# A change to a kernel

A Trainium2 kernel in raw Bass. Each change is traced through the code before it is run; then its result is given, and at the end why.

## The inputs

From the reference program:

~~~python
kernel_name = 'mk_flamingo_gated_d4_seqx_r8_5ed4c8'
~~~

The reference program's inputs, by name, type and shape:

~~~text
x: float32 [16, 128, 256]
ctx_2048: float32 [16, 128, 256]
g_xattn: float32 [4]
g_ffn: float32 [4]
L0_xattn_time_decay: float32 [256]
L0_xattn_time_first: float32 [256]
L0_ffn_input2: float32 [256, 256]
L0_ffn_scale: float32 []
L0_ffn_scale1: float32 []
L1_xattn_Wh: float32 [2, 128, 128]
L1_xattn_wg_w: float32 [256, 256]
L1_xattn_wo_w: float32 [256, 256]
L1_xattn_gn_gamma: float32 [256]
L1_xattn_gn_beta: float32 [256]
L1_ffn_gate_w: float32 [256, 32]
L1_ffn_wg: float32 [32, 256, 96]
L1_ffn_wu: float32 [32, 256, 96]
L1_ffn_wd: float32 [32, 96, 256]
L1_ffn_sg: float32 [256, 192]
L1_ffn_su: float32 [256, 192]
L1_ffn_sd: float32 [192, 256]
L2_ffn_gate_w: float32 [704, 256]
L2_ffn_up_w: float32 [704, 256]
L2_ffn_down_w: float32 [256, 704]
L2_ffn_gate_s: float32 [704]
L2_ffn_up_s: float32 [704]
L2_ffn_down_s: float32 [256]
L3_ffn_gate_w: float32 [1024, 256]
L3_ffn_gate_b: float32 [1024]
L3_ffn_val_w: float32 [1024, 256]
L3_ffn_val_b: float32 [1024]
L3_ffn_out_w: float32 [256, 1024]
L3_ffn_out_b: float32 [256]
~~~

## The kernel

This version passes the check below. Parts that the changes do not touch are left out, as marked.

~~~python
from contextlib import ExitStack
import concourse.bass as bass
from concourse import mybir
B, T, C = 16, 128, 256
P = 128
CH = C // P
GB = 4
NG = B // GB
W = GB * T
EPS = 1e-5
GN_EPS = 1e-3
F32 = mybir.dt.float32
# ... lines 13 to 17 left out
AX = mybir.AxisListType
class Steps:
    def __init__(self, eng, sem, base=0, guard=None):
        self.eng, self.sem, self.base, self.guard, self.n = eng, sem, base, guard, 0
    def on(self, ins):
        self.n += 1
        ins.then_inc(self.sem, 1)
    def __call__(self, ins):
        self.on(ins)
        self.eng.wait_ge(self.sem, self.base + self.n)
        if self.guard:
            self.eng.sem_inc(self.guard, 1)
class Phase:
    def __init__(self, nc, ctx, name):
        self.nc, self.ctx, self.name = nc, ctx, name
# ... lines 33 to 42 left out
    def sem(self, name):
        s = self.ctx.enter_context(self.nc.semaphore(f"{self.name}_{name}"))
        self.sems.append(s.num)
        return s
    def sb(self, name, shape, dt=F32):
        return self.ctx.enter_context(self.nc.sbuf_tensor(f"{self.name}_{name}", shape, dt))
# ... lines 49 to 52 left out
    def __init__(self, ph, stats, eps, scale=1.0):
# ... lines 54 to 59 left out
        step = Steps(dve, self.chain)
# ... lines 61 to 81 left out
def load_phase(nc, ctx, a, g):
    ph = Phase(nc, ctx, "load")
    loaded = ph.sem("loaded")
# ... lines 85 to 88 left out
    with nc.Block() as block:
        @block.sync
        def _(sp):
            sp.dma_start(g.x[:], a["x"].rearrange("b t c -> t b c")).then_inc(loaded, 16)
            sp.dma_start(gates_in[:], a["gates"]).then_inc(loaded, 16)
            sp.dma_start(g.ident[:], a["ident"]).then_inc(loaded, 16)
            sp.wait_ge(loaded, 48)
        @block.scalar
        def _(act):
            act.wait_ge(loaded, 48)
            nc.scalar.activation(g.gates[:], gates_in[:], ACT.Tanh).then_inc(tanh_done, 1)
        @block.vector
        def _(dve):
            dve.wait_ge(loaded, 48)
            nc.vector.tensor_copy(g.ident_bf[:], g.ident[:]).then_inc(bf_done, 1)
# ... lines 104 to 106 left out
def wkv_phase(nc, ctx, a, g):
    ph = Phase(nc, ctx, "wkv")
# ... lines 109 to 119 left out
    sb = ph.sb("sb", [P, 2, CH, W])
# ... lines 121 to 141 left out
    with nc.Block() as block:
# ... lines 143 to 174 left out
        def _(dve):
# ... lines 176 to 180 left out
            nc.vector.tensor_tensor(ch[:, 4], decay_in[:, 1], ch[:, 2], ALU.subtract).then_inc(ch_ready, 1)
# ... lines 182 to 231 left out
def fp8_phase(nc, ctx, a, g):
    ph = Phase(nc, ctx, "fp8")
# ... lines 234 to 244 left out
    psq = [ph.ps(f"q{i}", [P, CH, W], BF16) for i in range(2)]
# ... lines 246 to 261 left out
    with nc.Block() as block:
# ... lines 263 to 293 left out
        def _(act):
            with act.Fori(0, NG // 2) as j:
                for k in range(2):
                    act.wait_ge(qt_made, 2 * j + k + 1)
                    nc.scalar.copy(qt[:, k], psq[k][:]).then_inc(qt_ready, 1)
# ... lines 299 to 316 left out
RH = 2
def retention_scores_phase(nc, ctx, a, g):
    ph = Phase(nc, ctx, "scores")
# ... lines 320 to 344 left out
    v_ready = ph.sem("v_ready")
    w_ready = ph.sem("w_ready")
    s_made = ph.sem("s_made")
    chain = ph.sem("chain")
    c_dram = a["ctx_t"].rearrange("h p (n w) -> n p h w", w=W)
    with nc.Block() as block:
# ... lines 351 to 362 left out
        def _(dve):
            norm.on_vector(nc, dve)
            with dve.Fori(0, NG) as n:
# ... lines 366 to 370 left out
                nc.vector.tensor_copy(g.v[:, bass.ds(n * GB, GB)].rearrange("p b c -> p (b c)"),
                                      ps_b[:].rearrange("p a b -> p (a b)")).then_inc(v_ready, 1)
            dve.wait_ge(s_made, NG)
# ... lines 374 to 378 left out
            dve.wait_ge(v_ready, NG)
        @block.scalar
        def _(act):
            with act.Fori(0, NG) as n:
                act.wait_ge(xt_made, n + 1)
                nc.scalar.copy(xt[:], ps_a[:]).then_inc(xt_ready, 1)
                act.wait_ge(q_made, n + 1)
                nc.scalar.copy(qt[:], ps_b[:]).then_inc(q_ready, 1)
# ... lines 387 to 391 left out
        def _(pe):
            pe.wait_ge(w_loaded, 48)
            def group(j, k, first, last):
# ... lines 395 to 408 left out
                if not (first is True):
                    pe.wait_ge(v_ready, n)
# ... lines 411 to 426 left out
                ins.then_inc(s_made, 1)
# ... lines 428 to 437 left out
def retention_out_phase(nc, ctx, a, g):
    ph = Phase(nc, ctx, "ret")
# ... lines 440 to 447 left out
    pso = [ph.ps(f"o{i}", [P, RH, GB, P]) for i in range(2)]
# ... lines 449 to 462 left out
    with nc.Block() as block:
# ... lines 464 to 469 left out
        def _(act):
            with act.Fori(0, NG // 2) as j:
                for k in range(2):
                    act.wait_ge(o_made, 2 * j + k + 1)
                    dst = o[:, bass.ds((2 * j + k) * GB, GB)].rearrange("p b (h c) -> p h b c", h=RH)
                    nc.scalar.copy(dst, pso[k][:]).then_inc(o_ready, 1)
            with act.Fori(0, NG // 2) as j:
                for k in range(2):
                    act.wait_ge(yt_made, 2 * j + k + 1)
                    nc.scalar.copy(yt[:, k], pso[k][:].rearrange("p h b c -> p h (b c)")).then_inc(yt_ready, 1)
# ... lines 480 to 535 left out
    ph = Phase(nc, ctx, "keep")
    g.v = ph.sb("v", [P, B, C])
    g.w = ph.sb("w", [P, B, C])
    g.at = ph.sb("at", [P, RH, T])
# ... lines 540 to 547 left out
def split_norm(nc, ctx, a, g, name, router):
    ph = Phase(nc, ctx, name)
# ... lines 550 to 558 left out
    if router:
# ... lines 560 to 571 left out
        passed = ph.sem("passed")
# ... lines 573 to 579 left out
    with nc.Block() as block:
# ... lines 581 to 585 left out
        def _(dve):
# ... lines 587 to 594 left out
            with dve.Fori(0, NG // 2) as j:
# ... lines 596 to 599 left out
                if router:
                    step = Steps(dve, chain, per * j)
                    for k in range(2):
                        dve.wait_ge(scores_ready, 2 * j + k + 1)
                        for i in range(GB):
                            dve.sem_inc(passed, 1)
# ... lines 606 to 610 left out
                        for i in range(GB):
                            dve.sem_inc(passed, 1)
# ... lines 613 to 619 left out
                        nc.vector.tensor_tensor(parts[:, k, :, NE + 1:2 * NE + 1], comb[:], comb_high[:],
                                                ALU.subtract).then_inc(parts_ready, 1)
        @block.scalar
        def _(act):
            with act.Fori(0, NG // 2) as j:
                for k in range(2):
                    n = 2 * j + k
                    act.wait_ge(xt_made, n + 1)
                    nc.scalar.copy(xt[:, k], psx[k][:]).then_inc(xt_ready, 1)
                    act.wait_ge(xt_ready, n + 1)
                    nc.scalar.copy(g.xh[:, :, bass.ds(n * W, W)], xt[:, k]).then_inc(high_ready, 1)
                if router:
# ... lines 632 to 635 left out
                    for k in range(2):
                        n = 2 * j + k
                        act.wait_ge(comb_made, n + 1)
                        nc.scalar.copy(g.cbt[:, bass.ds(n * W, W)], psc[k][0:CR, :]).then_inc(comb_ready, 1)
# ... lines 640 to 643 left out
        def _(pool):
            with pool.Fori(0, NG // 2) as j:
                for k in range(2):
                    n = 2 * j + k
                    pool.wait_ge(high_ready, n + 1)
                    for h in range(CH):
                        nc.gpsimd.tensor_tensor(g.xl[:, h, bass.ds(n * W, W)], xt[:, k, h],
                                                g.xh[:, h, bass.ds(n * W, W)], ALU.subtract).then_inc(low_ready, 1)
# ... lines 652 to 678 left out
def gated_ffn(nc, ctx, a, g, name, groups, weights, gate, combine=None, scales=None):
    ph = Phase(nc, ctx, name)
# ... lines 681 to 683 left out
    low = [ph.sb(f"low{i}", [P, most, 3 * C], F32R) for i in range(min(2, len(groups)))]
# ... lines 685 to 692 left out
    loaded = ph.sem("loaded")
# ... lines 694 to 721 left out
    with nc.Block() as block:
# ... lines 723 to 737 left out
        def split_high(act, grp):
            n = groups[grp]
            act.wait_ge(loaded, 16 * (grp + 1))
            if grp >= 2:
                act.wait_ge(down_done, 1 + counts[grp - 1])
            nc.scalar.copy(high[grp % 2][:, 0:n], raw[:, 0:n]).then_inc(high_ready, 1)
        def split_low(pool, grp):
# ... lines 745 to 748 left out
            nc.gpsimd.tensor_tensor(low[grp % 2][:, 0:n], raw[:, 0:n], high[grp % 2][:, 0:n], ALU.subtract).then_inc(
                low_ready, 1)
        @block.scalar
        def _(act):
            split_high(act, 0)
            for grp, n in enumerate(groups):
                if grp + 1 < len(groups):
                    split_high(act, grp + 1)
                with act.Fori(0, CHUNKS) as c:
                    for t in range(n):
# ... lines 759 to 765 left out
                        nc.scalar.copy(hid_h[:, t % 3], hid[:, t % 2]).then_inc(hid_h_ready, 1)
        @block.gpsimd
        def _(pool):
            split_low(pool, 0)
            for grp, n in enumerate(groups):
                if grp + 1 < len(groups):
                    split_low(pool, grp + 1)
                with pool.Fori(0, CHUNKS) as c:
                    for t in range(n):
                        idx = counts[grp] + n * c + t
                        pool.wait_ge(hid_h_ready, idx + 1)
                        nc.gpsimd.tensor_tensor(hid_l[:, t % 3], hid[:, t % 2], hid_h[:, t % 3],
                                                ALU.subtract).then_inc(hid_l_ready, 1)
        @block.vector
        def _(dve):
            nc.vector.engine_nop().then_inc(prod_ready, 1)
            nc.vector.engine_nop().then_inc(x_done, 1)
            nc.vector.engine_nop().then_inc(hid_l_ready, 1)
# ... lines 784 to 788 left out
            for grp, n in enumerate(groups):
# ... lines 790 to 793 left out
                with dve.Fori(0, CHUNKS) as c:
                    for t in range(n):
# ... lines 796 to 804 left out
                        else:
# ... lines 806 to 808 left out
                            nc.vector.engine_nop().then_inc(prod_ready, 1)
# ... lines 810 to 812 left out
                    if scales:
                        wide = down[:].rearrange("p (o c) -> p o c", o=1).to_broadcast([P, GB, C])
                        nc.vector.tensor_tensor(scaled[:], ys, wide, ALU.mult).then_inc(chain, 1)
                        dve.wait_ge(chain, CHUNKS * grp + c + 1)
                        nc.vector.tensor_tensor(xs, scaled[:], xs, ALU.add).then_inc(x_done, 1)
                    else:
                        nc.vector.scalar_tensor_tensor(xs, ys, g.gates[:, gate:gate + 1], xs, ALU.mult,
                                                       ALU.add).then_inc(x_done, 1)
            dve.wait_ge(x_done, 1 + CHUNKS * len(groups))
            with dve.Fori(0, B) as b:
# ... lines 823 to 825 left out
        def _(pe):
            pe.sem_inc(down_done, 1)
            for grp, n in enumerate(groups):
                wh, wl = high[grp % 2], low[grp % 2]
# ... lines 830 to 832 left out
                def up(c, t):
# ... lines 834 to 842 left out
                    for dst, off in ((psg[t % 2], 0), (psu[t % 2], C)):
                        m = 0
                        for h in range(CH):
                            at = slice(off + h * P, off + (h + 1) * P)
                            for wt, xt in ((wh, g.xh), (wl, g.xh), (wh, g.xl)):
                                ins = nc.tensor.matmul(dst[:], wt[:, t, at], xt[:, h, cols], start=(m == 0),
# ... lines 849 to 855 left out
                def down_product(c, t):
# ... lines 857 to 860 left out
                    for i in range(GB):
                        at = slice(i * T, (i + 1) * T)
                        for m, (ht, wt) in enumerate(((hid_h, wh), (hid_h, wl), (hid_l, wh))):
                            ins = nc.tensor.matmul(psy[:, i * C:(i + 1) * C], ht[:, t % 3, at], wt[:, t, 2 * C:3 * C],
# ... lines 865 to 867 left out
                with pe.Fori(0, CHUNKS) as c:
# ... lines 869 to 874 left out
    ph = Phase(nc, ctx, "exp")
# ... lines 876 to 881 left out
        gated_ffn(nc, inner, a, g, "moe", [6, 6, 6, 4, 4], "moe_w", 5, combine="moe_sel")
def swiglu_phase(nc, ctx, a, g):
    ph = Phase(nc, ctx, "swi")
    g.xh = ph.sb("xh", [P, CH, TOK], F32R)
    g.xl = ph.sb("xl", [P, CH, TOK], F32R)
    with ExitStack() as inner:
        split_norm(nc, inner, a, g, "swi_norm", False)
    with ExitStack() as inner:
        gated_ffn(nc, inner, a, g, "ffn", [6], "swi_w", 6, scales=("swi_unit", "swi_down"))
HT = 8
BLK = 32
NBLK = P // BLK
# ... lines 894 to 902 stand in the diff
def pipeline(eng, first, last, count, behind, ahead, body):
    lo = behind + (behind + first) % 2
    rounds = (count - ahead - lo) // 2
    for b in range(first, lo):
        body(b, b % 2)
    with eng.Fori(0, rounds) as j:
        for i in range(2):
            body(2 * j + (lo + i), (lo + i) % 2)
    for b in range(lo + 2 * rounds, last + 1):
        body(b, b % 2)
def within(b):
    return not isinstance(b, int) or 0 <= b < B
def channel_attention_phase(nc, ctx, a, g):
    ph = Phase(nc, ctx, "ca")
    norm = Norm(ph, g.stats, EPS)
    rstd_s = ph.sb("rstd_s", [P, B])
    sel_raw = ph.sb("sel_raw", [P, 2, NGRP, P])
# ... lines 920 to 933 stand in the diff
    qs = [ph.sb(f"qs{i}", [P, NGRP, C], F32R) for i in range(2)]
    qs_max = [ph.sb(f"qs_max{i}", [P, NGRP, C], F32R) for i in range(2)]
    neg_max = ph.sb("neg_max", [P, 2, NGRP, NBLK, BLK], F32R)
# ... lines 937 to 946 stand in the diff
    pso = ph.ps("o", [P, NGRP, C])
    const_loaded = ph.sem("const_loaded")
    k_loaded = [ph.sem(f"k_loaded{i}") for i in range(2)]
    setup = ph.sem("setup")
    const_ready = ph.sem("const_ready")
    passed = ph.sem("passed")
    pool_chain = ph.sem("pool_chain")
# ... lines 954 to 961 stand in the diff
    smax_made = ph.sem("smax_made")
    max_done = ph.sem("max_done")
    rows_made = ph.sem("rows_made")
    qm_ready = ph.sem("qm_ready")
    s_made = ph.sem("s_made")
    prob_ready = ph.sem("prob_ready")
    high_ready = ph.sem("high_ready")
    low_ready = {True: ph.sem("low_by_vector"), False: ph.sem("low_by_pool")}
    av_done = ph.sem("av_done")
    o_ready = ph.sem("o_ready")
    ot_made = ph.sem("ot_made")
# ... lines 973 to 980 stand in the diff
        if n < 0:
            b, n = b - 1, n + NS
        if within(b):
            mine = n in ON_VECTOR
            same = [t for t in range(NS) if (t in ON_VECTOR) == mine]
            eng.wait_ge(low_ready[mine], len(same) * b + same.index(n) + 1)
    def take_low(eng, engine, b, n):
        mine = n in ON_VECTOR
        eng.wait_ge(high_ready, NS * b + n + 1)
        wait(eng, av_done, NS * b + n + 1 - BUFS)
        engine.tensor_tensor(prob_l[:, n % BUFS], prob[:, n % BUFS], prob_h[:, n % BUFS],
                             ALU.subtract).then_inc(low_ready[mine], 1)
    with nc.Block() as block:
        @block.sync
# ... lines 995 to 1076 stand in the diff
                other = (k + 1) % 2
# ... lines 1078 to 1085 stand in the diff
                    grps = slice(2 * pair, 2 * pair + 2)
                    nc.vector.tensor_tensor(qs_max[i][:, grps].rearrange("p g c -> p (g c)"), psq[:, pair],
                                            qs[i][:, grps].rearrange("p g c -> p (g c)"),
# ... lines 1089 to 1096 stand in the diff
                    step(nc.vector.tensor_scalar(q[:], g.x[:, n], norm.mean[:, bass.ds(n, 1)],
                                                 rstd_s[:, bass.ds(n, 1)], ALU.subtract, ALU.mult))
                    wait(dve, qs_made, b + 2)
                    step(nc.vector.tensor_copy(qh[:], q[:]))
# ... lines 1101 to 1125 stand in the diff
                    nc.vector.scalar_tensor_tensor(g.x[:, n], psq[:, 1, 0:C], g.gates[:, 2:3], g.x[:, n], ALU.mult,
                                                   ALU.add).then_inc(x_done, 1)
                for n in range(NS):
                    if within(b + 1):
                        maximum(n)
                    if n == 0 and within(b):
                        add_max(b, k, 1)
                    if n == 1 and within(b + 2):
                        stack_k()
                    if n and within(b) and n - 1 in ON_VECTOR:
                        take_low(dve, nc.vector, b, n - 1)
                    if n == 0 and within(b - 1) and NS - 1 in ON_VECTOR:
                        take_low(dve, nc.vector, b - 1, NS - 1)
                    if n == 3 and within(b + 2):
                        make_q()
                    if n == 4 and within(b - 1):
                        normalise()
                    if n == 6 and within(b + 1):
                        add_max(b + 1, other, 0)
                    if n == 6 and within(b - 1):
                        residual()
                if step.n < NDVE:
                    dve.sem_inc(chain, NDVE - step.n)
            pipeline(dve, -2, B, B, 1, 2, body)
            dve.wait_ge(x_done, B)
            with dve.Fori(0, B) as b:
                nc.vector.bn_stats(g.stats[:, b], g.x[:, b]).then_inc(setup, 1)
            dve.wait_ge(setup, step.n + B)
        @block.scalar
        def _(act):
            def body(b, k):
                def evacuate(pair):
# ... lines 1158 to 1164 stand in the diff
                        act.wait_ge(s_made, NS * b + n + 1)
                        wait_low(act, b, n - BUFS)
                        nc.scalar.activation(prob[:, n % BUFS], pss[:], ACT.Exp).then_inc(prob_ready, 1)
                    if n == NS - 1 and within(b + 2):
                        act.wait_ge(qs_made, b + 3)
                        nc.scalar.copy(qs[k][:].rearrange("p g c -> p (g c)"),
                                       psq[:].rearrange("p a b -> p (a b)")).then_inc(qs_ready, 1)
                    if within(b):
                        act.wait_ge(prob_ready, NS * b + n + 1)
                        wait(act, av_done, NS * b + n + 1 - BUFS)
                        nc.scalar.copy(prob_h[:, n % BUFS], prob[:, n % BUFS]).then_inc(high_ready, 1)
                    if n in (0, 2) and within(b - 1):
                        evacuate(n // 2)
            pipeline(act, -2, B, B, 1, 2, body)
        @block.tensor
        def _(pe):
            pe.wait_ge(const_ready, 1)
            def body(b, k):
                other = (k + 1) % 2
                def stack_q():
                    pe.wait_ge(q_ready, b + 3)
                    wait(pe, qm_ready, 2 * (b + 1) + 1)
                    wait(pe, x_done, b)
                    for grp in range(NGRP):
                        dst = psq[:, grp // 2, (grp % 2) * C:(grp % 2 + 1) * C]
                        nc.tensor.matmul(dst, sel[:, 0, grp], qh[:], start=True, stop=False)
                        ins = nc.tensor.matmul(dst, sel[:, 1, grp], ql[:], start=False, stop=True)
                    ins.then_inc(qs_made, 1)
                def max_rows(batch, pair):
                    pe.wait_ge(max_done, NS * batch + 4 * pair + 4)
                    for grp in (2 * pair, 2 * pair + 1):
                        dst = psq[:, pair, (grp % 2) * C:(grp % 2 + 1) * C]
                        for half in range(2):
                            ins = nc.tensor.matmul(dst, neg_max[:, half, grp].rearrange("p m e -> p (m e)"),
                                                   spread[:, half], start=(half == 0), stop=(half == 1))
                    ins.then_inc(rows_made, 1)
                def scores(n):
                    grp, quarter = n // 2, n % 2
                    if n % 4 == 0:
# ... lines 1204 to 1223 stand in the diff
                def scores_for_max(n):
# ... lines 1225 to 1235 stand in the diff
                def transpose_sums():
                    pe.wait_ge(o_ready, 2 * b)
                    pe.wait_ge(qm_ready, 2 * b + 2) if within(b) else pe.wait_ge(qm_ready, 2 * B)
# ... lines 1239 to 1253 stand in the diff
                        pe.wait_ge(qs_ready, b + 2)
                    max_rows(b, 1)
                for n in range(NS):
                    if within(b):
                        scores(n)
                    if n >= LAG and within(b):
                        values(b, k, n - LAG)
                    if n < LAG and within(b - 1):
                        values(b - 1, other, n + NS - LAG)
                    if within(b + 1):
                        scores_for_max(n)
                    if n == 4 and within(b - 1):
                        transpose_sums()
                    if n == 5 and within(b - 1):
                        transpose_result()
                    if n == 5 and within(b + 1):
                        max_rows(b + 1, 0)
                    if n == 6 and within(b + 2):
                        stack_q()
            pipeline(pe, -2, B, B, 1, 2, body)
HEADS = 16
HC = C // HEADS
HH = P // HC
def causal_attention_phase(nc, ctx, a, g):
    ph = Phase(nc, ctx, "causal")
# ... lines 1279 to 1283 left out
    kin = ph.sb("kin", [P, 2, CH, T])
    vin = ph.sb("vin", [P, 2, C])
# ... lines 1286 to 1293 left out
    rec = ph.sb("rec", [P, HEADS, 1])
    pt = ph.sb("pt", [P, 2, HH, T])
    ot = ph.sb("ot", [P, CH, T])
    out = ph.sb("out", [P, HEADS, HC])
    psq = ph.ps("q", [P, 2, C])
    pss = [ph.ps(f"s{i}", [P, HH, T]) for i in range(2)]
    psp = ph.ps("p", [P, HH, T])
    pso = ph.ps("o", [P, CH, T])
    const_loaded = ph.sem("const_loaded")
    kv_loaded = [ph.sem(f"kv_loaded{i}") for i in range(2)]
    setup = ph.sem("setup")
    const_ready = ph.sem("const_ready")
    passed = ph.sem("passed")
    pool_chain = ph.sem("pool_chain")
# ... lines 1308 to 1311 left out
    s_made = ph.sem("s_made")
# ... lines 1313 to 1322 left out
    NPOOL = HH + 2
    NDVE = 4
    AHEAD = 3
    with nc.Block() as block:
        @block.sync
        def _(sp):
            sp.dma_start(hmask[:], a["causal_hmask"]).then_inc(const_loaded, 16)
            sp.dma_start(tri_in[:], a["causal_tri"]).then_inc(const_loaded, 16)
            k_dram = a["ctx_t"].rearrange("h p (b t) -> b p h t", t=T)
            def load(b, k):
                sp.dma_start(kin[:, k], k_dram[b]).then_inc(kv_loaded[k], 16)
                sp.dma_start(vin[:, k], a["ctx"][b]).then_inc(kv_loaded[k], 16)
            for k in range(2):
                load(k, k)
# ... lines 1337 to 1341 left out
        def _(pool):
            pool.wait_ge(const_loaded, 32)
            pool.wait_ge(const_ready, 1)
            with pool.Fori(0, B // 2) as j:
                step = Steps(pool, pool_chain, 2 * NPOOL * j, guard=passed)
                for k in range(2):
                    pool.wait_ge(kv_loaded[k], 32 * j + 32)
                    pool.wait_ge(o_made, AHEAD + 2 * j + k - 1)
                    pool.sem_inc(passed, 1)
# ... lines 1351 to 1359 left out
                    pool.sem_inc(kv_ready, 1)
        @block.vector
        def _(dve):
# ... lines 1363 to 1365 left out
            dve.wait_ge(const_loaded, 32)
# ... lines 1367 to 1369 left out
            nc.vector.engine_nop().then_inc(const_ready, 1)
            with dve.Fori(0, B // 2) as j:
                step = Steps(dve, chain, 2 * NDVE * j)
                for k in range(2):
                    b = 2 * j + k
                    nc.vector.tensor_scalar(q[:], g.x[:, b], norm.mean[:, bass.ds(b, 1)], rstd_s[:, bass.ds(b, 1)],
                                            ALU.subtract, ALU.mult).then_inc(q_ready, 1)
                    for h in range(CH):
                        dve.wait_ge(s_made, CH * b + h + 1)
                        nc.vector.tensor_reduce(mx[:, h], pss[h][:], AX.X, ALU.max).then_inc(max_done, 1)
                        dve.wait_ge(max_done, CH * b + h + 1)
                        nc.vector.tensor_tensor(s[:, h], pss[h][:], mx[:, h].to_broadcast([P, HH, T]),
                                                ALU.subtract).then_inc(s_ready, 1)
                    for h in range(CH):
                        dve.wait_ge(prob_ready, CH * b + h + 1)
                        nc.vector.tensor_reduce(total[:, h * HH:(h + 1) * HH], prob[:, h], AX.X,
                                                ALU.add).then_inc(total_done, 1)
# ... lines 1387 to 1395 left out
        def _(act):
            with act.Fori(0, B // 2) as j:
                for k in range(2):
                    b = 2 * j + k
                    act.wait_ge(qt_made, b + 1)
                    nc.scalar.copy(qt[:], psq[:, 0].rearrange("p (h t) -> p h t", t=T)).then_inc(qt_ready, 1)
# ... lines 1402 to 1404 left out
                    for h in range(CH):
                        act.wait_ge(pt_made, CH * b + h + 1)
                        nc.scalar.copy(pt[:, h], psp[:]).then_inc(pt_ready, 1)
                    act.wait_ge(o_made, AHEAD + b + 1)
                    nc.scalar.copy(ot[:], pso[:]).then_inc(ot_ready, 1)
        @block.tensor
        def _(pe):
            pe.wait_ge(const_ready, 1)
            pe.sem_inc(o_made, AHEAD)
            with pe.Fori(0, B // 2) as j:
                for k in range(2):
# ... lines 1416 to 1422 left out
                    for h in range(CH):
# ... lines 1424 to 1427 left out
                        ins.then_inc(s_made, 1)
# ... lines 1429 to 1448 left out
def bit_phase(nc, ctx, a, g):
    ph = Phase(nc, ctx, "bit")
# ... lines 1451 to 1499 left out
    NDVE = 17
    with nc.Block() as block:
# ... lines 1502 to 1519 left out
        def _(dve):
# ... lines 1521 to 1523 left out
            for n in range(3):
# ... lines 1525 to 1532 left out
                nc.vector.tensor_scalar(wq[n][:], w[:], MAGIC_ROUND, None, ALU.subtract).then_inc(w_free, 1)
                dve.wait_ge(w_free, n + 1)
            nc.vector.engine_nop().then_inc(w_ready, 1)
# ... lines 1536 to 1544 left out
            with dve.Fori(0, B // 2) as j:
# ... lines 1546 to 1552 left out
                for k in range(2):
# ... lines 1554 to 1557 left out
                    nc.vector.scalar_tensor_tensor(pre[:, k], ps_g[:], sx[:, k, 2:3], bias[0][:], ALU.mult,
                                                   ALU.add).then_inc(pre_ready, 1)
# ... lines 1560 to 1563 left out
                for k in range(2):
# ... lines 1565 to 1568 left out
                    nc.vector.scalar_tensor_tensor(g.x[:, b], y[:, k], g.gates[:, 7:8], g.x[:, b], ALU.mult,
                                                   ALU.add).then_inc(x_ready, 1)
        @block.scalar
        def _(act):
            with act.Fori(0, B // 2) as j:
                for k in range(2):
                    act.wait_ge(qt_made, 2 * j + k + 1)
                    nc.scalar.copy(qxt[:, k], ps_q[:]).then_inc(qt_ready, 1)
# ... lines 1577 to 1580 left out
                for k in range(2):
                    b = 2 * j + k
                    act.wait_ge(ht_made, b + 1)
                    nc.scalar.copy(qht[:, k], ps_t[:]).then_inc(ht_ready, 1)
# ... lines 1585 to 1622 left out
        ins = nc.tensor.transpose(ps_t[:, i], qh[:, k, i * P:(i + 1) * P], g.ident_bf[:])
# ... lines 1624 to 1628 left out
        ins = nc.tensor.matmul(ps_y[:], qht[:, k, i], out_w[:, i], start=(i == 0), stop=(i == HB - 1))
    ins.then_inc(y_made, 1)
def store_phase(nc, ctx, a, g):
    ph = Phase(nc, ctx, "store")
# ... lines 1633 to 1644 left out
def program(nc, a, out, phases=None):
    g = Shared()
    g.out = out
    with ExitStack() as outer:
# ... lines 1649 to 1652 left out
        g.ident = whole.sb("ident", [P, P])
# ... lines 1654 to 1657 left out
def lay_out(x, ctx_2048, g_xattn, g_ffn, **w):
    import numpy as np
    def rows(v):
        return np.ascontiguousarray(np.broadcast_to(np.asarray(v).reshape(1, -1), (P, np.asarray(v).size)))
    def halves(v):
        return np.ascontiguousarray(np.asarray(v).reshape(CH, P).T)
    a = {}
    a["x"] = np.ascontiguousarray(x)
    a["gates"] = rows(np.concatenate([g_xattn, g_ffn]))
    a["ident"] = np.eye(P, dtype=np.float32)
    a["ctx_t"] = np.ascontiguousarray(np.transpose(np.asarray(ctx_2048), (2, 0, 1)).reshape(CH, P, B * T))
    a["decay"] = np.ascontiguousarray(np.stack([halves(w["L0_xattn_time_decay"]), halves(w["L0_xattn_time_first"])], 1))
    def contraction(m):
        m = np.asarray(m)
        return np.ascontiguousarray(m.reshape(-1, P, m.shape[1]).transpose(1, 0, 2))
    a["fp8_w"] = contraction(w["L0_ffn_input2"])
    a["fp8_scales"] = rows(np.stack([w["L0_ffn_scale"], w["L0_ffn_scale1"]]))
    a["ret_wh"] = np.ascontiguousarray(np.transpose(np.asarray(w["L1_xattn_Wh"]), (1, 0, 2)))
    a["ret_wg"] = contraction(w["L1_xattn_wg_w"])
    a["ret_wo"] = contraction(w["L1_xattn_wo_w"])
    a["ret_gamma"] = rows(w["L1_xattn_gn_gamma"])
    a["ret_beta"] = rows(w["L1_xattn_gn_beta"])
    idx = np.arange(T)
    age = idx[:, None] - idx[None, :]
    gam = 1.0 - 2.0 ** (-5.0 - np.arange(RH))
    d = np.where(age >= 0, gam[:, None, None] ** -age.astype(np.float64), 0.0)
    d = d / np.sqrt(d.sum(-1))[:, None, :] / np.sqrt(C // RH)
    a["ret_mask"] = np.ascontiguousarray(d.transpose(2, 0, 1).astype(np.float32))
    def gated(gate, up, down, tiles):
        out = np.zeros((tiles, P, 3 * C), np.float32)
        for n, m in enumerate((gate, up)):
            wide = np.zeros((C, tiles * P), np.float32)
            wide[:, :m.shape[1]] = m
            out[:, :, n * C:(n + 1) * C] = wide.reshape(CH, P, tiles, P).transpose(2, 1, 0, 3).reshape(tiles, P, C)
        tall = np.zeros((tiles * P, C), np.float32)
        tall[:down.shape[0]] = down
        out[:, :, 2 * C:] = tall.reshape(tiles, P, C)
        return out
    def side_by_side(experts, shared):
        return np.concatenate([np.transpose(np.asarray(experts), (1, 0, 2)).reshape(C, NE * FE), np.asarray(shared)], 1)
# ... lines 1698 to 1700 left out
    a["moe_w"] = gated(side_by_side(w["L1_ffn_wg"], w["L1_ffn_sg"]), side_by_side(w["L1_ffn_wu"], w["L1_ffn_su"]),
                       np.concatenate([np.asarray(w["L1_ffn_wd"]).reshape(NE * FE, C), np.asarray(w["L1_ffn_sd"])]),
                       tiles)
    owner = np.minimum(np.arange(tiles * P) // FE, NE)
    one = (np.arange(NE + 1)[:, None] == owner[None, :]).astype(np.float32)
    a["moe_sel"] = np.concatenate([one, one])
    inter = w["L2_ffn_gate_w"].shape[0]
    tiles = -(-inter // P)
    a["swi_w"] = gated(np.asarray(w["L2_ffn_gate_w"]).T, np.asarray(w["L2_ffn_up_w"]).T,
                       np.asarray(w["L2_ffn_down_w"]).T, tiles)
    unit = np.zeros((2, tiles * P), np.float32)
    unit[0, :inter], unit[1, :inter] = w["L2_ffn_gate_s"], w["L2_ffn_up_s"]
    a["swi_unit"] = np.ascontiguousarray(unit.reshape(2, tiles, P).transpose(2, 0, 1))
    a["swi_down"] = rows(w["L2_ffn_down_s"])
    ctx = np.asarray(ctx_2048)
    kst = np.zeros((B, NBLK, BLK // HT, HT, NGRP, C), np.float32)
# ... lines 1717 to 1724 stand in the diff
        for m in range(NBLK):
            for c in range(HT):
                sel[tok[grp, m, c], 0, grp, m, 0:2, c] = 1.0
                sel[tok[grp, m, c], 1, grp, m, 2, c] = 1.0
# ... lines 1729 to 1735 stand in the diff
    a["causal_tri"] = np.ascontiguousarray(np.repeat(tri[:, None], 4, 1))
    a["bit_gate_w"] = contraction(np.asarray(w["L3_ffn_gate_w"]).T).reshape(P, -1)
    a["bit_val_w"] = contraction(np.asarray(w["L3_ffn_val_w"]).T).reshape(P, -1)
    a["bit_out_w"] = contraction(np.asarray(w["L3_ffn_out_w"]).T).reshape(P, -1)
    a["bit_gate_b"] = rows(w["L3_ffn_gate_b"])
    a["bit_val_b"] = rows(w["L3_ffn_val_b"])
    a["bit_out_b"] = rows(w["L3_ffn_out_b"])
    return a
def kernel(**inputs):
    import numpy as np
    from concourse import bacc
    from concourse.bass_utils import run_bass_kernel_spmd
# ... lines 1748 to 1755 left out
~~~

## The check

Each version is built for the chip and then run in the instruction-level simulator with its race detector on. The run must end, and the outputs must be finite and agree with the reference within bounds. A version can fail by a data race, a semaphore race, a deadlock, NaN or inf, wrong values, a read of memory that it has not written, or a refusal by the build. The simulator fills memory that was never written with NaN and refuses most reads of bytes that still belong to an earlier tile.

## Change 1, to the kernel above

~~~diff
--- before.py
+++ after.py
@@ -894,9 +894,9 @@
 NGRP = T // BLK
 MAXROW = 3 * HT
 SB = C // BLK
-VC = NBLK * HT + NBLK
+VC = (NBLK + 1) * 2 * HT
 NS = 2 * NGRP
-ON_VECTOR = (0, 2, 3, 5, 7)
+ON_VECTOR = (1, 4, 6)
 def wait(eng, sem, value):
     if not isinstance(value, int) or value > 0:
         eng.wait_ge(sem, value)
@@ -920,14 +920,13 @@
     sel = ph.sb("sel", [P, 2, NGRP, P], F32R)
     spread = ph.sb("spread", [P, 2, C], F32R)
     pick = ph.sb("pick", [P, 2])
-    jmask = ph.sb("jmask", [P, NBLK])
     kin = ph.sb("kin", [P, 2, NGRP, C])
     khi = ph.sb("khi", [P, NGRP, C], F32R)
-    kst = ph.sb("kst", [P, NGRP, C], F32R)
-    kbd = [ph.sb(f"kbd{i}", [P, NGRP, SB, NBLK, BLK], F32R) for i in range(2)]
-    vin = ph.sb("vin", [P, 2, SB * NGRP, HT])
-    vparts = ph.sb("vparts", [P, 2, SB * NGRP, HT], F32R)
-    vbd = [ph.sb(f"vbd{i}", [P, SB * NGRP, 2, VC], F32R) for i in range(2)]
+    kst = ph.sb("kst", [P, 2, NGRP, C], F32R)
+    kbd = [ph.sb(f"kbd{i}", [P, NGRP, NBLK, C], F32R) for i in range(2)]
+    vin = ph.sb("vin", [P, 2, HT, SB * NGRP])
+    vparts = ph.sb("vparts", [P, 2, 2, HT, SB * NGRP], F32R)
+    vbd = [ph.sb(f"vbd{i}", [P, NBLK + 1, 2, HT, SB * NGRP], F32R) for i in range(2)]
     q = ph.sb("q", [P, C])
     qh = ph.sb("qh", [P, C], F32R)
     ql = ph.sb("ql", [P, C], F32R)
@@ -937,10 +936,10 @@
     prob = ph.sb("prob", [P, 4, 4 * C])
     prob_h = ph.sb("prob_h", [P, 4, 4 * C], F32R)
     prob_l = ph.sb("prob_l", [P, 4, 4 * C], F32R)
-    osb = ph.sb("osb", [2 * VC, NGRP, C])
-    rec = ph.sb("rec", [P, 2, NGRP, NBLK, 1])
-    vals = ph.sb("vals", [P, 2, NGRP, NBLK, HT])
-    at = ph.sb("at", [P, 2, NGRP, NBLK, HT])
+    osb = ph.sb("osb", [VC, NGRP, C])
+    rec = ph.sb("rec", [P, 2 * NGRP, NBLK])
+    vals = ph.sb("vals", [P, 2 * NGRP, NBLK, HT])
+    at = ph.sb("at", [P, 2 * NGRP, NBLK, HT])
     psq = ph.ps("q", [P, 2, 2 * C])
     psm = ph.ps("m", [P, 4 * C])
     pss = ph.ps("s", [P, 4 * C])
@@ -954,8 +953,9 @@
     chain = ph.sem("chain")
     khi_ready = ph.sem("khi_ready")
     kst_ready = ph.sem("kst_ready")
-    kbd_ready = ph.sem("kbd_ready")
-    v_ready = ph.sem("v_ready")
+    kbd_ready = [[ph.sem(f"kbd_ready{i}{pair}") for pair in range(2)] for i in range(2)]
+    vparts_ready = ph.sem("vparts_ready")
+    vbd_ready = [ph.sem(f"vbd_ready{i}") for i in range(2)]
     q_ready = ph.sem("q_ready")
     qs_made = ph.sem("qs_made")
     qs_ready = ph.sem("qs_ready")
@@ -973,8 +973,7 @@
     at_ready = ph.sem("at_ready")
     xt_made = ph.sem("xt_made")
     x_done = ph.sem("x_done")
-    NPOOL = 2 + 2 * NBLK
-    NDVE = 9
+    NDVE = 6
     BUFS = 4
     LAG = 3
     def wait_low(eng, b, n):
@@ -995,82 +994,73 @@
         def _(sp):
             sp.dma_start(sel_raw[:], a["ca_sel"]).then_inc(const_loaded, 16)
             sp.dma_start(pick[:], a["ca_pick"]).then_inc(const_loaded, 16)
-            sp.dma_start(jmask[:], a["ca_jmask"]).then_inc(const_loaded, 16)
             def load(b, k):
                 sp.dma_start(kin[:, k], a["ca_k"][b]).then_inc(k_loaded[k], 16)
                 sp.dma_start(vin[:, k], a["ca_v"][b]).then_inc(k_loaded[k], 16)
-            for k in range(2):
-                load(k, k)
-            with sp.Fori(1, B // 2) as j:
-                for k in range(2):
-                    sp.wait_ge(kst_ready, 2 * j + k - 1)
-                    sp.wait_ge(v_ready, 2 * j + k - 1)
-                    load(2 * j + k, k)
+            def body(b, k):
+                other = (k + 1) % 2
+                if within(b + 3):
+                    wait(sp, kst_ready, b + 2)
+                    wait(sp, vparts_ready, b + 2)
+                    sp.sem_inc(passed, 1)
+                    load(b + 3, other)
+                def block_k(pair):
+                    sp.wait_ge(kst_ready, b + 3)
+                    wait(sp, s_made, NS * b + 4 * pair + 4)
+                    for m in range(NBLK):
+                        rows, grps = slice(BLK * m, BLK * (m + 1)), slice(2 * pair, 2 * pair + 2)
+                        sp.dma_start(kbd[k][rows, grps, m].bitcast(F32), kst[rows, k, grps].bitcast(F32)).then_inc(kbd_ready[k][pair], 16)
+                if within(b + 2):
+                    block_k(0)
+                if within(b + 1):
+                    sp.wait_ge(vparts_ready, b + 2)
+                    wait(sp, av_done, NS * (b - 1) + NS)
+                    for m in range(NBLK):
+                        rows = slice(BLK * m, BLK * (m + 1))
+                        sp.dma_start(vbd[other][rows, m].bitcast(F32), vparts[rows, other].bitcast(F32)).then_inc(vbd_ready[other], 16)
+                if within(b + 2):
+                    block_k(1)
+            body(-3, 1)
+            pipeline(sp, -2, B, B, 1, 3, body)
         @block.gpsimd
         def _(pool):
-            pool.wait_ge(const_loaded, 48)
-            pool.wait_ge(const_ready, 1)
+            pool.wait_ge(const_loaded, 32)
             def body(b, k):
-                step = Steps(pool, pool_chain, NPOOL * (b + 2), guard=passed)
-                def loaded(n, i):
-                    pool.wait_ge(k_loaded[i], 16 * (n - i) + 32)
-                if within(b + 2):
-                    loaded(b + 2, k)
-                    wait(pool, kst_ready, b + 2)
-                    pool.sem_inc(passed, 1)
-                    nc.gpsimd.tensor_scalar(khi[:], kin[:, k], pick[:, 1:2], 1.0, ALU.mult, ALU.mult).then_inc(
-                        khi_ready, 1)
-                def block_k(grp):
-                    if within(b + 2):
-                        wait(pool, s_made, NS * b + 2 * grp + 2)
-                        pool.wait_ge(kst_ready, b + 3)
-                        pool.sem_inc(passed, 1)
-                        src = kst[:, grp].rearrange("p (s e) -> p s e", e=BLK)
-                        for m in range(NBLK):
-                            ins = nc.gpsimd.tensor_scalar(kbd[k][:, grp, :, m], src, jmask[:, m:m + 1], 1.0, ALU.mult,
-                                                          ALU.mult)
-                        ins.then_inc(kbd_ready, 1)
-                def block_v():
-                    if within(b + 1):
-                        i = (k + 1) % 2
-                        loaded(b + 1, i)
-                        pool.sem_inc(passed, 1)
-                        step(nc.gpsimd.tensor_scalar(vparts[:, 0], vin[:, i], 1.0, 0.0, ALU.mult, ALU.add))
-                        step(nc.gpsimd.tensor_tensor(vparts[:, 1], vin[:, i], vparts[:, 0], ALU.subtract))
-                        wait(pool, av_done, NS * (b - 1) + NS)
-                        pool.sem_inc(passed, 1)
-                        for t in range(2):
-                            for m in range(NBLK):
-                                rows = slice(BLK * m, BLK * (m + 1))
-                                step(nc.gpsimd.tensor_scalar(vbd[i][rows, :, t, HT * m:HT * (m + 1)],
-                                                             vparts[rows, t], 1.0, 0.0, ALU.mult, ALU.add))
-                        pool.sem_inc(v_ready, 1)
                 for n in range(NS):
                     if within(b) and n not in ON_VECTOR:
                         take_low(pool, nc.gpsimd, b, n)
-                    if n == 2:
-                        block_v()
-                    if n % 2:
-                        block_k(n // 2)
-                if step.n < NPOOL:
-                    pool.sem_inc(pool_chain, NPOOL - step.n)
+                    if n == 0 and within(b + 2):
+                        pool.wait_ge(k_loaded[k], 16 * (b + 2 - k) + 32)
+                        wait(pool, kst_ready, b + 2)
+                        pool.sem_inc(passed, 1)
+                        nc.gpsimd.tensor_scalar(khi[:], kin[:, k], pick[:, 1:2], 1.0, ALU.mult, ALU.mult).then_inc(
+                            khi_ready, 1)
+                    if n == 1 and within(b + 2):
+                        if not isinstance(b, int) or b >= 0:
+                            pool.wait_ge(vbd_ready[k], 32 * (b - k) + 64)
+                        pool.sem_inc(passed, 1)
+                        nc.gpsimd.tensor_scalar(vparts[:, k, 0], vin[:, k], 1.0, 0.0, ALU.mult, ALU.add).then_inc(
+                            pool_chain, 1)
+                        pool.wait_ge(pool_chain, b + 3)
+                        nc.gpsimd.tensor_tensor(vparts[:, k, 1], vin[:, k], vparts[:, k, 0], ALU.subtract).then_inc(
+                            vparts_ready, 1)
             pipeline(pool, -2, B, B, 1, 2, body)
         @block.vector
         def _(dve):
             norm.on_vector(nc, dve)
             step = Steps(dve, setup)
             step(nc.vector.tensor_scalar(rstd_s[:], norm.rstd[:], float(HT) ** -0.5, None, ALU.mult))
-            dve.wait_ge(const_loaded, 48)
+            dve.wait_ge(const_loaded, 32)
             step(nc.vector.tensor_copy(sel[:], sel_raw[:]))
             step(nc.vector.memset(spread[:].bitcast(F32), 0.0))
             for h in range(2):
                 step(nc.vector.tensor_copy(spread[:, h, h * P:(h + 1) * P], g.ident[:]))
             step(nc.vector.memset(neg_max[:].bitcast(F32), 0.0))
             for i in range(2):
+                step(nc.vector.memset(kbd[i][:].bitcast(F32), 0.0))
                 step(nc.vector.memset(vbd[i][:].bitcast(F32), 0.0))
                 for m in range(NBLK):
-                    col = NBLK * HT + m
-                    step(nc.vector.memset(vbd[i][BLK * m:BLK * (m + 1), :, 0, col:col + 1].bitcast(F32), 1.0))
+                    step(nc.vector.memset(vbd[i][BLK * m:BLK * (m + 1), NBLK, 0, m].bitcast(F32), 1.0))
             nc.vector.engine_nop().then_inc(const_ready, 1)
             def body(b, k):
                 step = Steps(dve, chain, NDVE * (b + 2))
@@ -1078,8 +1068,8 @@
                 def maximum(n):
                     grp, half = n // 2, n % 2
                     dve.wait_ge(smax_made, NS * (b + 1) + n + 1)
-                    view = psm[:].rearrange("p (s m e) -> p m s e", m=NBLK, e=BLK)
-                    nc.vector.tensor_reduce(neg_max[:, half, grp, :, MAXROW:MAXROW + 1], view, AX.XY, ALU.max,
+                    view = psm[:].rearrange("p (m c) -> p m c", m=NBLK)
+                    nc.vector.tensor_reduce(neg_max[:, half, grp, :, MAXROW:MAXROW + 1], view, AX.X, ALU.max,
                                             negate=True).then_inc(max_done, 1)
                 def add_max(batch, i, pair):
                     dve.wait_ge(rows_made, 2 * batch + pair + 1)
@@ -1089,8 +1079,10 @@
                                             ALU.add).then_inc(qm_ready, 1)
                 def stack_k():
                     dve.wait_ge(khi_ready, b + 3)
-                    wait(dve, kbd_ready, NGRP * (b + 2))
-                    nc.vector.scalar_tensor_tensor(kst[:], kin[:, k], pick[:, 0:1], khi[:], ALU.mult,
+                    if not isinstance(b, int) or b >= 0:
+                        for pair in range(2):
+                            dve.wait_ge(kbd_ready[k][pair], 32 * (b - k) + 64)
+                    nc.vector.scalar_tensor_tensor(kst[:, k], kin[:, k], pick[:, 0:1], khi[:], ALU.mult,
                                                    ALU.add).then_inc(kst_ready, 1)
                 def make_q():
                     n = b + 2
@@ -1101,25 +1093,13 @@
                     nc.vector.tensor_tensor(ql[:], q[:], qh[:], ALU.subtract).then_inc(q_ready, 1)
                 def normalise():
                     dve.wait_ge(ot_made, b)
-                    ot = psq[:, :, 0:NGRP * 2 * VC].rearrange("p h (g t n) -> p h g t n", g=NGRP, t=2)
-                    for half in range(2):
-                        step.on(nc.vector.reciprocal(rec[:, half].rearrange("p g m o -> p g (m o)"),
-                                                     ot[:, half, :, 0, NBLK * HT:VC]))
-                    for half in range(2):
-                        low = vals[:, half].rearrange("p g m c -> p g (m c)")
-                        step.on(nc.vector.tensor_copy(low, ot[:, half, :, 1, 0:NBLK * HT]))
-                    step(nc.vector.engine_nop())
-                    for half in range(2):
-                        low = vals[:, half].rearrange("p g m c -> p g (m c)")
-                        ins = nc.vector.tensor_tensor(low, ot[:, half, :, 0, 0:NBLK * HT], low, ALU.add)
-                        if half:
-                            step(ins)
-                        else:
-                            step.on(ins)
-                    nc.vector.tensor_tensor(at[:].rearrange("p h g m c -> p (h g) m c"),
-                                            vals[:].rearrange("p h g m c -> p (h g) m c"),
-                                            rec[:].rearrange("p h g m o -> p (h g) m o").to_broadcast(
-                                                [P, 2 * NGRP, NBLK, HT]), ALU.mult).then_inc(at_ready, 1)
+                    ot = psq[:].rearrange("p h (g n) -> p (h g) n", g=NGRP)[:, :, 0:VC].rearrange(
+                        "p u (m t c) -> p u m t c", t=2, c=HT)
+                    step.on(nc.vector.reciprocal(rec[:], ot[:, :, NBLK, 0, 0:NBLK]))
+                    step(nc.vector.tensor_copy(vals[:], ot[:, :, 0:NBLK, 1]))
+                    step(nc.vector.tensor_tensor(vals[:], ot[:, :, 0:NBLK, 0], vals[:], ALU.add))
+                    nc.vector.tensor_tensor(at[:], vals[:], rec[:].rearrange("p u (m o) -> p u m o", o=1).to_broadcast(
+                        [P, 2 * NGRP, NBLK, HT]), ALU.mult).then_inc(at_ready, 1)
                 def residual():
                     n = b - 1
                     dve.wait_ge(xt_made, b)
@@ -1158,7 +1138,7 @@
                     act.wait_ge(av_done, NS * (b - 1) + 4 * pair + 4)
                     if not isinstance(b, int) or b >= 2:
                         act.wait_ge(ot_made, b - 1)
-                    nc.scalar.copy(osb[:, 2 * pair:2 * pair + 2], pso[0:2 * VC, 2 * pair:2 * pair + 2]).then_inc(
+                    nc.scalar.copy(osb[:, 2 * pair:2 * pair + 2], pso[0:VC, 2 * pair:2 * pair + 2]).then_inc(
                         o_ready, 1)
                 for n in range(NS):
                     if within(b):
@@ -1204,20 +1184,23 @@
                         pe.wait_ge(qm_ready, 2 * b + n // 4 + 1)
                     wait(pe, prob_ready, NS * b + n)
                     for s in range(4):
-                        lhs = kbd[k][:, grp, 4 * quarter + s].rearrange("p m e -> p (m e)")
+                        blk = 4 * quarter + s
+                        lhs = kbd[k][:, grp].rearrange("p m (e s) -> p (m e) s", s=SB)[:, :, blk]
                         ins = nc.tensor.matmul(pss[:, s * C:(s + 1) * C], lhs, qs_max[k][:, grp], start=True,
                                                stop=True)
                     ins.then_inc(s_made, 1)
                 def values(batch, i, n):
                     grp, quarter = n // 2, n % 2
                     wait_low(pe, batch, n)
+                    if n == 0:
+                        pe.wait_ge(vbd_ready[i], 32 * (batch - i) + 64)
                     if n % 4 == 0:
                         wait(pe, o_ready, 2 * (batch - 1) + n // 4 + 1)
                     for s in range(4):
                         blk = 4 * quarter + s
-                        lhs = vbd[i][:, blk * NGRP + grp].rearrange("p t n -> p (t n)")
+                        lhs = vbd[i][:].rearrange("p m t c u -> p (m t c) u")[:, :, blk * NGRP + grp]
                         for part in (prob_h, prob_l):
-                            ins = nc.tensor.matmul(pso[0:2 * VC, grp], lhs, part[:, n % BUFS, s * C:(s + 1) * C],
+                            ins = nc.tensor.matmul(pso[0:VC, grp], lhs, part[:, n % BUFS, s * C:(s + 1) * C],
                                                    start=(blk == 0 and part is prob_h),
                                                    stop=(blk == SB - 1 and part is prob_l))
                     ins.then_inc(av_done, 1)
@@ -1225,11 +1208,11 @@
                     grp, half = n // 2, n % 2
                     if n == 0:
                         pe.wait_ge(qs_ready, b + 2)
-                    if half == 0:
-                        pe.wait_ge(kbd_ready, NGRP * (b + 1) + grp + 1)
+                    if n % 4 == 0:
+                        pe.wait_ge(kbd_ready[other][n // 4], 32 * (b + 1 - other) + 64)
                     wait(pe, max_done, NS * (b + 1) + n)
                     for s in range(2):
-                        rhs = kbd[other][:, grp, 4 * s:4 * s + 4].rearrange("p s m e -> p (s m e)")
+                        rhs = kbd[other][:, grp, 2 * s:2 * s + 2].rearrange("p m c -> p (m c)")
                         ins = nc.tensor.matmul(psm[:, s * 2 * C:(s + 1) * 2 * C],
                                                qs[other][:, grp, half * P:(half + 1) * P], rhs, start=True, stop=True)
                     ins.then_inc(smax_made, 1)
@@ -1239,15 +1222,14 @@
                     pe.sem_inc(passed, 1)
                     for half in range(2):
                         for grp in range(NGRP):
-                            ins = nc.tensor.transpose(psq[:, half, grp * 2 * VC:(grp + 1) * 2 * VC],
-                                                      osb[:, grp, half * P:(half + 1) * P],
-                                                      g.ident[0:2 * VC, 0:2 * VC])
+                            ins = nc.tensor.transpose(psq[:, half, grp * P:grp * P + VC],
+                                                      osb[:, grp, half * P:(half + 1) * P], g.ident[0:VC, 0:VC])
                     ins.then_inc(ot_made, 1)
                 def transpose_result():
                     pe.wait_ge(at_ready, b)
                     for half in range(2):
                         ins = nc.tensor.transpose(psq[:, 1, half * P:(half + 1) * P],
-                                                  at[:, half].rearrange("p g m c -> p (g m c)"), g.ident[:])
+                                                  at[:, half * NGRP:(half + 1) * NGRP].rearrange("p u m c -> p (u m c)"), g.ident[:])
                     ins.then_inc(xt_made, 1)
                 if within(b):
                     if within(b + 1):
@@ -1717,8 +1699,8 @@
     kst[:, :, 0:3] = ctx.reshape(B, NGRP, NBLK, HT, C).transpose(0, 2, 3, 1, 4)[:, :, None]
     kst[:, :, 3, 0] = 1.0
     a["ca_k"] = kst.reshape(B, P, NGRP, C)
-    vst = ctx.reshape(B, NGRP, NBLK, HT, SB, BLK).transpose(0, 2, 5, 4, 1, 3)
-    a["ca_v"] = np.ascontiguousarray(vst.reshape(B, P, SB * NGRP, HT))
+    vst = ctx.reshape(B, NGRP, NBLK, HT, BLK, SB).transpose(0, 2, 4, 3, 5, 1)
+    a["ca_v"] = np.ascontiguousarray(vst.reshape(B, P, HT, SB * NGRP))
     tok = np.arange(T).reshape(NGRP, NBLK, HT)
     sel = np.zeros((P, 2, NGRP, NBLK, BLK // HT, HT), np.float32)
     for grp in range(NGRP):
@@ -1729,7 +1711,6 @@
     a["ca_sel"] = sel.reshape(P, 2, NGRP, P)
     part = np.arange(P) % BLK // HT
     a["ca_pick"] = np.stack([part == 1, 1 - 2 * (part == 1)], 1).astype(np.float32)
-    a["ca_jmask"] = (np.arange(P)[:, None] // BLK == np.arange(NBLK)[None, :]).astype(np.float32)
     a["ctx"] = np.ascontiguousarray(ctx)
     a["causal_hmask"] = (np.arange(P)[:, None] // HC == np.arange(HH)[None, :]).astype(np.float32)
     tri = np.where(np.arange(T)[None, :] > np.arange(T)[:, None], -1e30, 0.0).astype(np.float32)
~~~

### Trace

1. Hunks in order.
- Constants: VC goes 36 to (4+1)·2·8 = 80, and ON_VECTOR becomes (1,4,6).
- Tiles: jmask goes. kst and vparts gain a slot dimension. kbd becomes [P,4,4,256], vin [P,2,8,32], vbd [P,5,2,8,32], osb [80,4,256]; rec, vals and at are flattened.
- Semaphores: kbd_ready becomes 2×2, vbd_ready and vparts_ready are new, v_ready goes. NDVE is 6.
- SP: runs the pipeline and issues the block-diagonal copies as DMAs. Pool: loses block_k and block_v. DVE: memsets kbd, reduces over X, gets a new stack_k wait and a shorter normalise.
- ACT and PE: row counts, stationary views, waits. Host: ca_v uses (BLK, SB) order, ca_jmask goes.

2. Space. kst grows 4 KiB, vparts 2 KiB, the two vbd 1 KiB each. The visible tiles of the phase (prob trio 48, kbd 32, vbd 20, qs and qs_max 16, the rest about 50 KiB) plus g.x at 16 KiB come near 182 KiB. That is well under the roughly 208 KiB the Trainium skill gives. PSUM tiles are unchanged at 2+2+2+2 banks.

3. Does the channel order agree between K and V? K: `"p m (e s) -> p (m e) s", s=SB` at blk picks channel 8e+blk on output partition (m,e). V: the host splits C as (BLK, SB) and transposes to (m, e, HT, SB, NGRP), so row (m,e) at u = blk·4+grp is also channel 8e+blk. They agree. The m and e strides are 256 and 8, and 32·8 = 256, so the merge is regular. The vbd merge (m t c) has step 32 and 80 columns.

4. Is kbd block diagonal? The memset zeroes it. The DMA writes `kbd[k][rows, grps, m]`, [32,2,256], from `kst[rows, k, grps]`, the same shape. Only rows of block m get column block m. Both sides are bitcast to F32, so no cast is asked of an SP DMA. The max view `"p (m c) -> p m c"` matches columns written as s·512 with two m blocks each; reducing X yields four values, as the old XY did.

5. Ones rows: `vbd[i][BLK*m:BLK*(m+1), NBLK, 0, m]` is column 64+m, all 32 u. The DMAs write only vbd[rows, m] with m<4, so these survive. Output row 64+m is the sum for block m. normalise reads `ot[:, :, NBLK, 0, 0:NBLK]`, columns 64..67: right. The remaining columns are memset zeros, so they hold no NaN.

6. Transposes: osb [80,128] with ident [0:80,0:80] to psq columns grp·128..grp·128+80, ending at 464 < 512. Each stays within one bank. The view with n=128 and u = h·4+g matches `at[:, half*NGRP:(half+1)*NGRP]`. The tensor_tensor has one PSUM input, ot, and vals in SBUF: legal.

7. Who orders the vbd and kbd memsets before the DMAs, now that Pool no longer waits for const_ready? SP at b=-2 runs `sp.wait_ge(kst_ready, b + 3)`, that is 1. kst_ready comes from a DVE op issued after every setup `step` had waited. The first vbd DMA is at b=-1, later on SP, so both are closed. Pool itself touches neither tile.

8. SP trips. body(-3,1) issues load(0,0). The pipeline has lo=2 and rounds=(16-3-2)//2=5: trips -2..1, 2..11, 12..16.
- b=-2: load(1,1), then kbd[0] both pairs, 64 each on kbd_ready[0][*].
- b=-1: load(2,0) after kst_ready 1 and vparts_ready 1; kbd[1] after kst_ready 2; vbd[0] from vparts[0], vbd_ready[0]=64.
- b=0: load(3,1) after 2 and 2; kbd[0] groups 0-1 after kst_ready 3 and s_made 4; vbd[1]; then groups 2-3 after s_made 8.
- b=12: load(15,1). b=13: kbd for batch 15. b=14: vbd for batch 15. Nothing follows.

9. Does every reuse have a wait? kin and vin slot `other` held batch b+1: kst_ready b+2 and vparts_ready b+2 cover both readers, since khi precedes kst through khi_ready and the first vparts op is covered by pool_chain. kst[k] is overwritten after kbd_ready[k][pair] ≥ 32(b-k)+64: for b=0 64, b=2 128, b=3 k=1 128, matching 64 per batch of the slot. vparts[k] uses the same formula on vbd_ready. vbd[other], last used by batch b-1, waits av_done 8b. kbd groups wait s_made; the max matmuls of that batch stand earlier on TensorE, where the Trainium skill says matmuls finish in program order.

10. Readers: scores_for_max at n%4==0 waits `32 * (b + 1 - other) + 64`: batch 1 slot 1 needs 64, batch 2 slot 0 needs 128. scores of the same batch comes a body later on PE, after those waits. values at n==0 waits vbd_ready; the tail call with b-1 starts at n=5, already behind that wait.

11. Can partial counts of two DMA sets meet one wait? The skill warns that DMAs in flight sharing a semaphore can fill another's count. Here four DMAs share it and only the full 64 is awaited. The next set for the slot needs kst_ready b+3 or vparts_ready b+3, and stack_k or Pool gives those only after seeing the previous full count. k_loaded is likewise held back by kst_ready. Sets never overlap.

12. Does the chain count fit? Per body: q, qh, reciprocal, copy, add = 5, while NDVE=6. `dve.sem_inc(chain, NDVE - step.n)` adds 1, so the next base 6(b+2) is met. The last step has already waited for all five, so the pad cannot mix with an outstanding one. The step before the multiply covers the reciprocal as well. pool_chain rises one per batch, and the wait of b+3 fits.

13. Deadlock? Split (1,4,6): DVE takes 1, 4, 6 at n=2, 5, 7; values need them at PE n=4, n=7 and the next body's n=1. DVE maximum(7) needs scores_for_max(7), after values(4), which needs low 4 at DVE n=5: earlier. take_low(6) needs av_done 8b+3, from PE n=5. Pool n=0 needs load(b+2), issued in SP trip b-1. Pool n=1 needs vbd of batch b, SP trip b-1, held by s_made 8(b-1)+4 and av_done 8(b-1), both from PE body b-1. DVE n=1 needs khi_ready b+3 from Pool n=0, whose take_low needs only ACT n=0. SP trip b block_k(1) needs s_made 8b+8, at PE n=7, which wants only batch b+1 kbd from trip b-1. No cycle. At the start, DVE maximum(0) at b=-1 needs kbd[0] from SP trip -2: available.

14. Weighing. No fault was found. The riskiest new access is the SP DMA into kbd[k] while PE may still read it, closed by `wait(sp, s_made, NS * b + 4 * pair + 4)`. What remains is the builder's view of strided fp32r stationary operands and of fp32r tiles filled by F32-typed DMAs, where the Trainium skill does not say there is a bar. The forecast is a pass.

Verdict before the run: it passes the check (chance of passing: 84 in 100).

### Result

The version passed the check.

## Why change 1 passed

A near version failed with a data race:

~~~text
RaceCondition: Single-core race (core 0)
WRITE(ca_kin) without proper synchronization with prior op READ(ca_kin) which is DVE instruction #760, but this WRITE is only synchronized with DVE instructions through #759. The current op is SDMA packets on HWDGE queue of SP (qSPDynamicHW) engines 0,1,2,3,4,5,6,7,8,9,10,11,12,13,14,15 (#35 on engine 0).
[cut]
~~~

From that version to this one:

~~~diff
--- before.py
+++ after.py
@@ -998,6 +998,4 @@
                 sp.dma_start(kin[:, k], a["ca_k"][b]).then_inc(k_loaded[k], 16)
                 sp.dma_start(vin[:, k], a["ca_v"][b]).then_inc(k_loaded[k], 16)
-            load(0, 0)
-            sp.wait_ge(const_ready, 1)
             def body(b, k):
                 other = (k + 1) % 2
@@ -1005,4 +1003,5 @@
                     wait(sp, kst_ready, b + 2)
                     wait(sp, vparts_ready, b + 2)
+                    sp.sem_inc(passed, 1)
                     load(b + 3, other)
                 def block_k(pair):
~~~

`kin` could break most easily in the SP block. The first load of batch 0 is issued once, by `body(-3, 1)`: there `wait(sp, kst_ready, b + 2)` gets -1 and waits for nothing, which is harmless because slot 0 has no reader yet. Each later load into a used slot waits on both readers: load(2,0) needs `kst_ready` 1 and `vparts_ready` 1.

The near version also had `load(0, 0)` and `sp.wait_ge(const_ready, 1)` in front; `body(-3, 1)` is outside the printed differences, so it stood there too. Batch 0 was then loaded twice. The first load let Pool make `khi` and DVE run `stack_k` on slot 0; the second had only `const_ready` before it.

That matches the message: likely #759 is the `engine_nop` that raises `const_ready`, and #760 the `stack_k` read of `kin[:, k]`, the next DVE instruction at b=-2. Dropping the extra load removes the race. The added `sp.sem_inc(passed, 1)` is not needed to explain it; alone it was not run. The rule, from code and message: each DMA write of a slot that another engine has already read needs a wait that covers that slot's readers.

The trace in hindsight. The forecast was right. Steps 8 and 9 decided it: step 8 finds load(0,0) issued by `body(-3,1)`, and step 9 puts the later loads behind the readers of the slot.

Step 13's "take_low needs only ACT n=0" leaves out `wait(eng, av_done, NS * b + n + 1 - BUFS)`, which is 8b-3, but holds in effect: ACT waits for the same count before the copy that raises `high_ready`, and PE meets it in body b-1, at its n=7. Step 13 is false where it says that PE n=7 "wants only batch b+1 kbd from trip b-1": earlier in the same body, at n=3, `values` also waits on `vbd_ready` for batch b. SP trip b-1 issues that too, so the conclusion of no cycle stands. In step 12 the next base after body b is 6(b+3); 6(b+2) is the base of body b itself.

The pass settles step 14's doubt about strided fp32r stationary operands and F32-typed DMAs for builder and simulator only; a chip was not run.

To carry over. When a prologue load is folded into a loop body whose guards are skipped for negative counts, count that each batch is loaded exactly once, and check that any load into a slot already read waits on that read.
